# A change to a kernel

A Trainium2 kernel in raw Bass for eight cores. Each change is traced through the code before it is run; then its result is given, and at the end why.

## The inputs

From the reference program:

~~~python
kernel_name = 'mk_flamingo_gated_d1_seqx_r4_c58f4e'
~~~

The reference program's inputs, by name, type and shape, before any split over the cores:

~~~text
x: float32 [4, 1024, 256]
ctx_1024: float32 [4, 77, 256]
mask_BxS2_ff1: float32 [4, 77]
g_xattn: float32 [1]
g_ffn: float32 [1]
L0_xattn_wq: float32 [256, 256]
L0_xattn_wk: float32 [256, 256]
L0_xattn_wv: float32 [256, 256]
L0_xattn_ln_gamma: float32 [256]
L0_xattn_ln_beta: float32 [256]
L0_xattn_dense_w: float32 [256, 256]
L0_xattn_dense_b: float32 [256]
L0_ffn_wqkv: float32 [2, 256, 1536]
L0_ffn_q_scale: float32 [2, 64]
L0_ffn_k_scale: float32 [2, 64]
L0_ffn_wo: float32 [2, 512, 256]
L0_ffn_ln_g: float32 [2, 256]
L0_ffn_ln_b: float32 [2, 256]
L0_ffn_w1: float32 [2, 256, 1364]
L0_ffn_b1: float32 [2, 1364]
L0_ffn_w2: float32 [2, 682, 256]
L0_ffn_b2: float32 [2, 256]
~~~

## The kernel

This version passes the check below. Parts that the changes do not touch are left out, as marked.

~~~python
from contextlib import ExitStack
import numpy as np
import concourse.bass as bass
from concourse import mybir
from concourse.alu_op_type import AluOpType as ALU
ACT = mybir.ActivationFunctionType
AX = mybir.AxisListType
F32 = mybir.dt.float32
BF16 = mybir.dt.bfloat16
F32R = mybir.dt.float32r
P = 128
D = 256
DC = D // P
NB, S = 4, 1024
CTX = 77
LAYERS = 2
# ... lines 17 to 22 left out
H, HD = 8, 64
INNER = H * HD
# ... lines 25 to 32 left out
T = 6
# ... lines 34 to 40 left out
XG = 2
NXG = QT // XG
W1_PIECES = 4
YG = 2
NYG = T // YG
def position_tables(first_token):
    half = np.arange(0, HD, 2, dtype=np.float32)
# ... lines 48 to 53 left out
    scale = (base[None, :] ** power[:, None]).astype(np.float32)
    scale = np.concatenate([scale, scale], -1)
# ... lines 56 to 78 left out
COL_W = COL["b1"] + LAYERS * 2 * NM
def program(nc, ctx_in, x_seq, x_own, xw_in, dw, rows_in, cols_in, kv_rows_in, wqkv, wo, w1, w2,
            tables_in, masks_in, blocks_in, ident_in, out):
    ctx = ExitStack()
    with ctx:
        place = {"": -(-nc.sbuf_base // 64) * 64}
        def sb(name, shape, dt=F32, over=None, skip=0):
            words = int(np.prod(shape[1:])) * (2 if dt == BF16 else 4) // 4
            place[name] = place[over] + 4 * skip if over else place[""]
            if not over:
                place[""] += -(-words * 4 // 32) * 32
            return nc.alloc_sbuf_tensor_at(name, shape, dt, offset=place[name])
# ... lines 91 to 94 left out
        state = sb("state", [P, T, D])
        x1 = sb("x1", [P, T, D])
        ident = sb("ident", [P, P])
        identb = sb("identb", [P, P], BF16)
        rows = sb("rows", [P, ROW_W])
        cols = sb("cols", [P, COL_W])
        tanh_g = sb("tanh_g", [P, 2])
# ... lines 102 to 116 left out
        tab = sb("tab", [P, LAYERS, T, 2, 2, HD])
        mask_sb = sb("mask_sb", [P, 2, 2, P], BF16)
        XW = T * P + 2
        xT = sb("xT", [P, 2, DC, XW], F32R)
        probs = sb("probs", [P, 2, 4, 2 * P])
        pT = sb("pT", [P, 2, 4, 2, P])
        kH = sb("kH", [P, HP, T, P], F32R)
        spare = sb("spare", [P, HP * T * P])
        kL = sb("kL", [P, HP, T, P], F32R)
        values = sb("values", [P, T, INNER])
        sq = sb("sq", [P, 2, INNER])
        ssum = sb("ssum", [P, 2 * H])
        rn = sb("rn", [P, 2, 2 * H])
        khat = sb("khat", [P, INNER])
        rot = sb("rot", [P, 2, 2, INNER])
        qS = sb("qS", [P, 2, HP, P], F32R)
        negmax = sb("negmax", [P, 2, H])
        rowmax = sb("rowmax", [P, 2, H])
        lsum = sb("lsum", [P, 2, H])
        linv = sb("linv", [P, H])
        linv_wide = sb("linv_wide", [P, INNER], over="spare")
        oraw = sb("oraw", [P, HP, P], over="spare", skip=INNER)
# ... lines 139 to 150 left out
        hid = sb("hid", [P, NM, NMAX], over="values", skip=INNER)
        hidl = sb("hidl", [P, NM, NMAX], F32R, over="hid")
        hidh = sb("hidh", [P, NM, NMAX], F32R, over="probs")
        gel = sb("gel", [P, 2, NMAX], over="probs", skip=NM * NMAX)
        minus_half = sb("minus_half", [P, 8])
        ones = sb("ones", [P, P])
        ps = [ctx.enter_context(nc.psum_tensor(f"ps{i}", [P, 512], F32)) for i in range(8)]
        xw = sb("xw", [P, DC, 3 * D], over="kH", skip=3840)
        dw_sb = sb("dw_sb", [P, DC, D], over="kH", skip=5376)
        kv_rows = sb("kv_rows", [CTX, 2, D], over="kL", skip=QT * D)
        gT = sb("gT", [P, D], over="sq")
        bT = sb("bT", [P, D], over="sq", skip=D)
        blocks = sb("blocks", [P, DC, KVC], over="kL", skip=QT * D + 2 * D)
        kvs = sb("kvs", [P, DC, KVC], over="sq", skip=2 * D)
        cst = sb("cst", [CTX, 2, 6])
        cmv = sb("cmv", [CTX, 2, 2])
        cve = sb("cve", [CTX, 2])
        crs = sb("crs", [CTX, 2])
        xq = sb("xq", [P, QT, D], over="kL")
        xT_all = sb("xT_all", [P, DC, S], over="probs")
        qn = sb("qn", [P, 2 * XG, D], over="onorm")
# ... lines 172 to 177 left out
        ctx_sb = sb("ctx_sb", [CTX, D], over="kH", skip=3328)
# ... lines 179 to 183 left out
        st_of, mv_of, ve_of, rs_of, nm_of = (
# ... lines 185 to 187 left out
        d_ctx, d_xw, d_rows, d_cols, d_own, d_dense, d_blocks, d_small, d_attn_w, d_output_w, d_tab, d_ffn_w, d_out = sems(
            "d_ctx d_xw d_rows d_cols d_own d_dense d_blocks d_small d_attn_w d_output_w d_tab d_ffn_w d_out")
        d_xq = [sem(f"d_xq{k}") for k in range(NXG)]
        d_xkv = sem("d_xkv")
        d_kv_rows = sem("d_kv_rows")
        d_ident = sem("d_ident")
        d_tab1 = sem("d_tab1")
        d_shifted = [sem(f"d_shifted{t}") for t in range(T)]
        consts_set, vp_ones, column_zeroed, tanh_done, folded, tab_ready = sems(
            "consts_set vp_ones column_zeroed tanh_done folded tab_ready")
        attn_hi, attn_lo, attn_lo_pool, w1_rounded, w1_split, w2_rounded, w2_split = sems(
            "attn_hi attn_lo attn_lo_pool w1_rounded w1_split w2_rounded w2_split")
        ctxT_ps, ctxT_ready, means_set, weights_mean, wq_centred, ctx_projected, ctx_stats, ctx_moments, ctx_var, ctx_rstd, ctx_normed, ctx_features = sems(
            "ctxT_ps ctxT_ready means_set weights_mean wq_centred ctx_projected ctx_stats ctx_moments ctx_var ctx_rstd ctx_normed ctx_features")
        key_values_ps, key_values_ready = sems("key_values_ps key_values_ready")
        st_done, mv_done, ve_done, rs_done, std_inverted, normed = (
# ... lines 204 to 206 left out
        beta_added, xT_ps, xT_ready, queries_ps, xqT_ps, relu_ready, qprime_ready, attended, dense_b_set = sems(
            "beta_added xT_ps xT_ready queries_ps xqT_ps relu_ready qprime_ready attended dense_b_set")
        z_sums_ready, z_ready, att_ready, attT_ps, attT_ready, dense_done, y_centred, x1_ready, x_ready = sems(
            "z_sums_ready z_ready att_ready attT_ps attT_ready dense_done y_centred x1_ready x_ready")
        halo_normed, ones_set, x1_gated, tab1_ready = sems("halo_normed ones_set x1_gated tab1_ready")
        hT_ps, hT_ready, hTlo_ready, v_proj, k_proj, q_proj, v_ready = sems(
            "hT_ps hT_ready hTlo_ready v_proj k_proj q_proj v_ready")
        k_squared, k_summed, k_clipped, k_inverted = sems("k_squared k_summed k_clipped k_inverted")
        q_squared, q_summed, q_clipped, q_inverted = sems("q_squared q_summed q_clipped q_inverted")
# ... lines 216 to 238 left out
        def row(name, width, at=0, parts=P):
            return rows[0:parts, ROW[name] + at:ROW[name] + at + width]
        def col(name, at=0, width=1, parts=P):
            return cols[0:parts, COL[name] + at:COL[name] + at + width]
# ... lines 243 to 245 left out
            return ps[5] if t else ps[0]
        def kT_bank(t):
# ... lines 248 to 253 stand in the diff
            return ps[4 + k % 2]
        def xqT_bank(k):
# ... lines 256 to 275 left out
        def _(sp):
            x_view = x_seq.rearrange("(a i m) d -> i a m d", i=2, m=QT)
            def load_x(k):
                for i in range(2):
                    sp.dma_start(xq[i * P // 2:(i + 1) * P // 2, k * XG:(k + 1) * XG, :], x_view[i, :, k * XG:(k + 1) * XG, :])\
                      .then_inc(d_xq[k], 16)
# ... lines 282 to 298 stand in the diff
                sp.dma_start(wo_in, wo[l].rearrange("(c p) n -> p c n", p=P)).then_inc(d_output_w, 16)
            def load_ffn_weights(l):
                sp.dma_start(w1_in, w1[l].rearrange("(c p) n -> p c n", p=P)).then_inc(d_ffn_w, 16)
                sp.dma_start(w2_in[0:MC, 0:NM - 1, :], w2[l][0:MC * (NM - 1), :].rearrange("(m p) n -> p m n", p=MC))\
                  .then_inc(d_ffn_w, 16)
                sp.dma_start(w2_in[0:MW[-1], NM - 1, :], w2[l][MC * (NM - 1):HID, :]).then_inc(d_ffn_w, 16)
            def load_shifted(l, t):
                half = slice(P, D)
                sp.wait_ge(x_attn, q_before(l, t) + 1)
                if l:
                    sp.wait_ge(hn_ready, q_before(l - 1, t) + 1)
                sp.dma_start(shifted[1:P - 1, t, :], state[0:P - 2, t, half]).then_inc(d_shifted[t], 16)
# ... lines 311 to 316 stand in the diff
            sp.dma_start(tab[:, 1, :, :, :, :], tables_in).then_inc(d_tab1, 16)
            for l in range(LAYERS):
                for t in range(1, T):
                    load_shifted(l, t)
                    if t == T - 3 and l + 1 < LAYERS:
                        sp.wait_ge(q_proj, q_before(l, T - 1) + 1)
                        load_qkv_weights(l + 1)
                if l + 1 < LAYERS:
                    load_output_weights(l + 1)
                    sp.wait_ge(x_ready, T + OWN * (l + 1))
                    load_ffn_weights(l + 1)
            out_view = out.rearrange("(w p) d -> p w d", p=P)
            for t in range(1, T):
                sp.wait_ge(summed_out, t)
                sp.dma_start(out_view[:, t - 1, :], x1[:, t, :]).then_inc(d_out, 16)
            sp.wait_ge(d_out, 16 * OWN)
        @block.gpsimd
        def _(pool):
# ... lines 335 to 337 left out
            pool.memset(f32(xT[:, 1, 1, 0:1]), 0.0).then_inc(column_zeroed, 1)
            pool.memset(minus_half[:, :], -0.5).then_inc(consts_set, 1)
            pool.wait_ge(consts_set, 1)
            def inverse_std(t, k, done):
                pool.wait_ge(ve_done[t], k + 1)
                pool.tensor_tensor(rs_of[t, k][:, :], ve_of[t, k][:, :], minus_half[:, 0:NORM_TILES[t][0]], ALU.pow)\
                    .then_inc(done, 1)
            def rstd_and_shift(t, k):
                inverse_std(t, k, std_inverted[t])
# ... lines 347 to 373 stand in the diff
                pool.tensor_tensor(rn[:, t % 2, c], ssum[:, c], minus_half[:, 0:H], ALU.pow).then_inc(inverted, 1)
            def invert_k(l, t):
                invert_norms(t, kv_before(l, t), 0, k_clipped, k_inverted)
            def invert_q(l, t):
                invert_norms(t, q_before(l, t), 1, q_clipped, q_inverted)
            def rotate_keys(l, t):
# ... lines 380 to 382 left out
                src = khat[:, :].rearrange("p (h d) -> p h d", h=H)
# ... lines 384 to 387 left out
                for a in range(2):
                    ins = pool.tensor_tensor(
                        dst[:, :, 1 - a, :], src[:, :, a, :],
                        tab[:, l, t:t + 1, 1, 1, a * 32:a * 32 + 32].to_broadcast((P, H, 32)), ALU.mult)
                ins.then_inc(k_prod, 1)
            def split_w1(l, piece, pieces):
                width = DC * 2 * HID // pieces
                part = slice(piece * width, (piece + 1) * width)
# ... lines 396 to 412 left out
            def group_rstd(l, g):
                n = len(GROUPS[g])
                pool.wait_ge(ffn_var, l * NG + g + 1)
                pool.tensor_tensor(frs[:, 0:n], fve[:, 0:n], minus_half[:, 0:n], ALU.pow).then_inc(ffn_rstd, 1)
# ... lines 417 to 420 left out
            def add_b2(l, g):
                for t in GROUPS[g]:
# ... lines 423 to 425 left out
                    pool.tensor_tensor(state[:, t, :], state[:, t, :], row("b2", D, l * D), ALU.add).then_inc(b2_added, 1)
            def split_hid(l, g):
                width = len(GROUPS[g]) * P
                for m in range(NM):
                    pool.wait_ge(hid_hi, (l * NG + g) * NM + m + 1)
# ... lines 431 to 449 stand in the diff
                for t in range(1, T):
                    if t == T - 1:
                        group_rstd(l, 0)
                    if t > 1 or l:
# ... lines 454 to 463 stand in the diff
                    if t == 4:
                        split_w2(l)
# ... lines 466 to 478 left out
        def _(act):
            def copy_ctxT():
                act.wait_ge(ctxT_ps, 1)
                act.activation(ctxT[:, :, 0:CTX], ps[6][:, 0:D].rearrange("p (c t) -> p c t", c=DC)[:, :, 0:CTX],
                               ACT.Copy).then_inc(ctxT_ready, 1)
            def normalise(t, k, src, dst):
                for j in range(NORM_TILES[t][0]):
                    act.wait_ge(rs_done[t], k + 1)
                    act.activation(dst(j), src(j), ACT.Identity, bias=nm_of[t, k][:, j:j + 1],
                                   scale=rs_of[t, k][:, j:j + 1]).then_inc(normed[t], 1)
            def x_in(k):
                act.wait_ge(xT_ps, k + 1)
                act.activation(xT_all[:, :, k * XG * P:(k + 1) * XG * P], xT_bank(k)[:, :].rearrange("p (c t) -> p c t", c=DC),
                               ACT.Copy).then_inc(xT_ready, 1)
            def q_in(k):
                normalise("lnq", k, lambda j: ps[k][:, j * D:(j + 1) * D], lambda j: qn[:, k % 2 * XG + j, :])
            def q_out(k):
                act.wait_ge(xqT_ps, k + 1)
                act.wait_ge(d_cols, 16)
                for c in range(DC):
                    act.activation(qTs[:, c, k * XG:(k + 1) * XG, :],
                                   xqT_bank(k)[:, c * D:(c + 1) * D].rearrange("p (j t) -> p j t", j=XG),
                                   ACT.Relu, bias=col("q_beta", c), scale=col("q_gamma", c)).then_inc(relu_ready, 1)
            def round_attn(l):
                act.wait_ge(d_attn_w, (l + 1) * 16)
                for loaded, hi, _ in attn_parts()[0:3]:
                    act.activation(hi, loaded, ACT.Copy).then_inc(attn_hi, 1)
            def round_output(l):
                act.wait_ge(d_output_w, (l + 1) * 16)
# ... lines 508 to 527 stand in the diff
                act.wait_ge(attT_ps, n + 1)
                act.activation(attT[:, :, 4 * n:4 * n + 4, :],
                               att_bank(n)[:, :].rearrange("p (h i a) -> p i h a", h=4, i=2), ACT.Copy).then_inc(attT_ready, 1)
            def inner_input(k):
                for j in range(YG):
                    t = k * YG + j
# ... lines 534 to 547 stand in the diff
                act.wait_ge(k_summed, n)
                act.wait_ge(k_proj, n + 1)
                act.activation(sq[:, 0, :], k_bank(t)[:, :], ACT.Square).then_inc(k_squared, 1)
            def square_q(l, t):
                n = q_before(l, t)
                act.wait_ge(q_summed, n)
                act.wait_ge(q_prod, n + 1)
                act.activation(sq[:, 1, :], ps[4][:, :], ACT.Square).then_inc(q_squared, 1)
            def copy_v(l, t):
                act.wait_ge(v_proj, kv_before(l, t) + 1)
                act.activation(values[:, value_slot(l, t), :], v_bank(t)[:, :], ACT.Copy).then_inc(v_ready, 1)
            def round_q(l, t):
                act.wait_ge(qT_ps, q_before(l, t) + 1)
                act.activation(qS[:, 0, :, :], ps[4][:, :].rearrange("p (h t) -> p h t", h=HP), ACT.Copy).then_inc(q_hi, 1)
            def round_k(l, t):
                act.wait_ge(kT_ps, kv_before(l, t) + 1)
                act.activation(kH[:, :, t, :], kT_bank(t)[:, :].rearrange("p (h t) -> p h t", h=HP), ACT.Copy)\
                   .then_inc(k_hi, 1)
            def exps(l, t, a):
                n = q_before(l, t)
                act.wait_ge(pT_ps, 2 * n)
                for i in range(4):
                    h = 4 * a + 2 * (i % 2) + i // 2
                    act.wait_ge(bias_ready, 4 * n + 2 * a + i // 2 + 1)
                    act.activation(probs[:, a, i, :], ps[2 * a + i // 2][:, (i % 2) * D:(i % 2 + 1) * D], ACT.Exp,
                                   scale=rn[:, t % 2, H + h:H + h + 1], bias=negmax[:, t % 2, h:h + 1],
                                   accum_out=lsum[:, t % 2, h:h + 1]).then_inc(exped, 1)
            def copy_pT(l, t, a):
# ... lines 576 to 578 left out
                for i in range(2):
                    ins = act.activation(pT[:, a, 2 * i:2 * i + 2, :, :],
                                         ps[2 * a + i][:, :].rearrange("p (h b q) -> p h b q", h=2, b=2), ACT.Copy)
                ins.then_inc((pTA_ready, pTB_ready)[a], 1)
            def copy_o(l, t):
# ... lines 584 to 586 left out
                act.activation(oraw[:, :, :], ps[7][:, :].rearrange("p (h t) -> p h t", h=HP), ACT.Copy).then_inc(o_copied, 1)
            def step(l, t):
                if t > 1:
                    copy_o(l, t - 1)
                exps(l, t, 0)
                square_k(l, t + 1)
# ... lines 593 to 598 stand in the diff
                round_q(l, t + 1)
                round_k(l, t + 1)
                if t + 2 < T:
                    copy_v(l, t + 2)
            def copy_hnT(l, g):
                act.wait_ge(expanded, (l * NG + g) * 2 * NM)
                for c in range(DC):
                    act.wait_ge(hnT_ps, (l * NG + g) * DC + (DC if g == 0 else c + 1))
                    act.activation(hnT[:, c, 0:group_width(g)], hnT_bank(g, c), ACT.Identity,
                                   bias=col("ln", l * 2 * DC + DC + c), scale=col("ln", l * 2 * DC + c)).then_inc(hnT_ready, 1)
            def gelu(l, g, m):
                act.wait_ge(expanded, (l * NG + g) * 2 * NM + 2 * m + (2 if g == 0 else 1))
                act.wait_ge(hid_ready, (l * NG + g) * NM + (m - 1 if m else 0))
                act.activation(gel[0:MW[m], m % 2, 0:group_width(g)], hidden_bank(g, m, 0)[0:MW[m]], ACT.Gelu,
                               bias=col("b1", l * 2 * NM + NM + m, parts=MW[m])).then_inc(gelu_ready, 1)
            act.preload_act_table_set("natural_log_exp_and_others")
# ... lines 615 to 639 stand in the diff
                copy_hnT(l, 0)
                exps(l, T - 1, 0)
# ... lines 642 to 663 left out
        def _(pe):
# ... lines 665 to 670 left out
            def transposes_context():
                pe.wait_ge(d_ident, 16)
                pe.wait_ge(d_ctx, 16)
                for c in range(DC):
                    mm = pe.transpose(ps[6][:, c * P:c * P + CTX], ctx_sb[:, c * P:(c + 1) * P], ident[0:CTX, 0:CTX])
                mm.then_inc(ctxT_ps, 1)
# ... lines 677 to 686 left out
            def project_context():
                pe.wait_ge(ctxT_ready, 1)
                pe.wait_ge(d_xkv, 16)
                for c in range(DC):
                    mm = pe.matmul(ps[6][0:CTX, :], ctxT[:, c, 0:CTX], xw[:, c, D:3 * D], start=(c == 0), stop=(c == DC - 1))
                mm.then_inc(ctx_projected, 1)
            def key_values():
                pe.wait_ge(ctx_features, 2)
                for c in range(DC):
                    mm = pe.matmul(ps[6][:, c * KVC:(c + 1) * KVC], kp[:, c * P:(c + 1) * P], vp[:, c, :],
                                   start=True, stop=True)
                mm.then_inc(key_values_ps, 1)
            def queries(k):
                pe.wait_ge(wq_centred, 1)
                pe.wait_ge(xT_ready, k + 1)
                for j in range(XG):
                    for c in range(DC):
                        mm = pe.matmul(ps[k][:, j * D:(j + 1) * D], xT_all[:, c, (k * XG + j) * P:(k * XG + j + 1) * P],
                                       wq_c[:, c, :], start=(c == 0), stop=(c == DC - 1))
                mm.then_inc(queries_ps, 1)
            def transposes_q(k):
                pe.wait_ge(*((relu_ready, DC * (k - 1)) if k > 1 else (xT_ready, k + XG + 1)))
                for j in range(XG):
                    pe.wait_ge(normed["lnq"], XG * k + j + 1)
                    for c in range(DC):
                        mm = pe.transpose(xqT_bank(k)[:, c * D + j * P:c * D + (j + 1) * P],
                                          qn[:, k % 2 * XG + j, c * P:(c + 1) * P], ident[:, :])
                mm.then_inc(xqT_ps, 1)
# ... lines 715 to 730 left out
            def set_dense_b(k):
                pe.wait_ge(d_rows, 16)
                for t in range(k * YG, (k + 1) * YG):
                    pe.matmul(y_bank(t), ident[:, :], row("dense_b", D), start=(t % YG == 0), stop=False)
            def dense():
                heads = P // ROWS_OF_HEAD
                pe.wait_ge(d_dense, 16)
                for t in range(T):
                    pe.wait_ge(attT_ready, t // 2 + 1)
                    for c in range(DC):
                        mm = pe.matmul(y_bank(t),
                                       attT[:, c, t * heads:(t + 1) * heads, :].rearrange("p h a -> p (h a)"),
                                       dw_sb[:, c, :], start=False, stop=(c == DC - 1 and t % YG == YG - 1))
# ... lines 744 to 761 stand in the diff
            transposes_q(3)
# ... lines 763 to 772 left out
            def transpose_h(l, t, after, count):
                pe.wait_ge(x_ready, inputs_ready(l, t))
# ... lines 775 to 781 stand in the diff
                for c in range(DC):
                    at = t * P + 1 - c
                    for n, (a, b) in enumerate(HALF_SPLIT):
                        mm = pe.matmul(bank[:, :], xT[:, a, c, at:at + P], wqkv_s[b][:, c, i * INNER:(i + 1) * INNER],
                                       start=(c == n == 0), stop=(c == DC - 1 and n == 2))
                mm.then_inc(done, 1)
# ... lines 788 to 799 left out
            def transpose_q(l, t):
                pe.wait_ge(q_prod, q_before(l, t) + 1)
                pe.wait_ge(q_squared, q_before(l, t) + 1)
                transpose_rotated(l, 0, ps[4], qT_ps)
# ... lines 804 to 909 left out
            def contract(l, g, j):
                t = GROUPS[g][j]
                for m in range(NM):
                    pe.wait_ge(hid_lo, (l * NG + g) * NM + m + 1)
                    for k, (a, b) in enumerate(HALF_SPLIT):
                        mm = pe.matmul(output_bank(t), (hidh, hidl)[a][0:MW[m], m, j * P:(j + 1) * P],
# ... lines 916 to 932 stand in the diff
                for t in range(1, T - 1):
# ... lines 934 to 991 left out
        def _(dve):
# ... lines 993 to 1023 left out
            def context_stats():
                dve.wait_ge(ctx_projected, 1)
                for i in range(2):
                    dve.bn_stats(cst[:, i, :], ps[6][0:CTX, i * D:(i + 1) * D]).then_inc(ctx_stats, 1)
                dve.wait_ge(ctx_stats, 2)
                for i in range(2):
                    dve.bn_aggr(cmv[:, i, :], cst[:, i, :]).then_inc(ctx_moments, 1)
                dve.wait_ge(ctx_moments, 2)
                dve.tensor_scalar(cve[:, :], cmv[:, :, 1], EPS6, None, ALU.add).then_inc(ctx_var, 1)
            def context_centred():
                dve.wait_ge(d_kv_rows, 16)
                for i in range(2):
                    dve.scalar_tensor_tensor(out=kvh[:, i, :], in0=ps[6][0:CTX, i * D:(i + 1) * D], scalar=cmv[:, i, 0:1],
                                             in1=kv_rows[:, 0, :], op0=ALU.subtract, op1=ALU.mult).then_inc(ctx_normed, 1)
            def context_features():
                dve.wait_ge(ctx_rstd, 1)
                dve.wait_ge(ctx_normed, 2)
                for i in range(2):
                    dve.scalar_tensor_tensor(out=kvh[:, i, :], in0=kvh[:, i, :], scalar=crs[:, i:i + 1],
                                             in1=kv_rows[:, 1, :], op0=ALU.mult, op1=ALU.add).then_inc(ctx_normed, 1)
                dve.wait_ge(d_cols, 16)
                dve.wait_ge(ctx_normed, 4)
                dve.tensor_scalar(kp[:, :], kvh[:, 0, :], 0.0, EPS6, ALU.max, ALU.add).then_inc(ctx_normed, 1)
                em = col("mask", parts=CTX)
                dve.wait_ge(vp_ones, 1)
                dve.tensor_scalar(vp[:, :, 0:P], kvh[:, 1, :].rearrange("p (c e) -> p c e", c=DC), em, None, ALU.mult)\
                   .then_inc(ctx_features, 1)
                dve.wait_ge(ctx_normed, 5)
                dve.tensor_scalar(kp[:, :], kp[:, :], em, None, ALU.mult).then_inc(ctx_features, 1)
            def mask_key_values():
                dve.wait_ge(key_values_ps, 1)
                dve.wait_ge(d_blocks, 16)
                dve.tensor_tensor(kvs[:, :, :], ps[6][:, 0:DC * KVC].rearrange("p (c n) -> p c n", c=DC),
                                  blocks[:, :, :], ALU.mult).then_inc(key_values_ready, 1)
            def add_eps(k):
                dve.wait_ge(relu_ready, DC * (k + 1))
                part = qTs[:, :, XG * k:XG * (k + 1), :]
                dve.tensor_scalar(part, part, EPS6, None, ALU.add).then_inc(qprime_ready, 1)
            def divide(k):
# ... lines 1063 to 1069 left out
                part = zinv[:, XG * k:XG * (k + 1), :]
                dve.reciprocal(part, part).then_inc(z_ready, 1)
                dve.wait_ge(z_ready, k + 1)
                for j in range(XG):
                    n = XG * k + j
                    dve.tensor_tensor(
# ... lines 1076 to 1078 left out
                        ALU.mult).then_inc(att_ready, 1)
            def y_stats(k):
                dve.wait_ge(dense_done, (k + 1) * YG)
                stats("lno", k, lambda j: y_bank(k * YG + j), EPS6)
            def centre(k):
                for j in range(YG):
                    t = k * YG + j
# ... lines 1086 to 1092 stand in the diff
                    t = k * YG + j
                    dve.scalar_tensor_tensor(out=x1[:, t, :], in0=x1[:, t, :], scalar=rs_of["lno", k][:, j:j + 1],
                                             in1=state[:, t, :], op0=ALU.mult, op1=ALU.add).then_inc(x1_ready, 1)
                dve.wait_ge(x1_ready, (k + 1) * YG)
                stats("lnf", k, lambda j: x1[:, k * YG + j, :], EPS5)
            def scale_tables():
                dve.wait_ge(d_tab, 16)
                for i in range(2):
                    scale = row("qk_scale", HD, i * HD).unsqueeze(1)
                    for a in range(2):
                        ins = dve.tensor_tensor(tab[:, 0, :, i, a, :], tab[:, 0, :, i, a, :],
                                                scale.to_broadcast((P, T, HD)), ALU.mult)
                ins.then_inc(tab_ready, 1)
# ... lines 1106 to 1138 stand in the diff
                dve.wait_ge(on_ready, n + 1)
                dve.tensor_copy(oT[:, 0, :, :], onorm[:, :, :]).then_inc(oT_ready, 1)
                dve.wait_ge(oT_ready, n + 1)
                dve.tensor_tensor(oT[:, 1, :, :], onorm[:, :, :], f32(oT[:, 0, :, :]), ALU.subtract).then_inc(oTlo_ready, 1)
            def sum_squares(l, n, half, squared, summed, clipped):
                c = slice(half * H, half * H + H)
                dve.wait_ge(squared, n + 1)
                dve.tensor_reduce(ssum[:, c], sq[:, half, :].rearrange("p (h d) -> p h d", h=H), AX.X, ALU.add)\
                   .then_inc(summed, 1)
                dve.wait_ge(summed, n + 1)
                dve.wait_ge((k_inverted, q_inverted)[half], n)
                dve.tensor_scalar(ssum[:, c], ssum[:, c], 1e-24, (1.0, 1.0 / 64.0)[half], ALU.max, ALU.mult)\
                   .then_inc(clipped, 1)
            def sum_k(l, t):
                sum_squares(l, kv_before(l, t), 0, k_squared, k_summed, k_clipped)
            def sum_q(l, t):
                sum_squares(l, q_before(l, t), 1, q_squared, q_summed, q_clipped)
            def rotate(l, t, i, src, done):
                dve.tensor_tensor(rot[:, i, 0, :].rearrange("p (h d) -> p h d", h=H), src.rearrange("p (h d) -> p h d", h=H),
                                  tab[:, l, t:t + 1, i, 0, :].to_broadcast((P, H, HD)), ALU.mult)
                dst = rot[:, i, 1, :].rearrange("p (h a e) -> p h a e", h=H, a=2)
                src = src.rearrange("p (h a e) -> p h a e", h=H, a=2)
                for a in range(2):
                    ins = dve.tensor_tensor(
                        dst[:, :, 1 - a, :], src[:, :, a, :],
                        tab[:, l, t:t + 1, i, 1, a * 32:a * 32 + 32].to_broadcast((P, H, 32)), ALU.mult)
# ... lines 1165 to 1172 stand in the diff
            def rotate_halo_keys():
                dve.wait_ge(khat_ready, 1)
                rotate(0, 0, 1, khat[:, :], k_prod)
            def normalise_keys(l, t):
                n = kv_before(l, t)
                dve.wait_ge(k_inverted, n + 1)
                dve.wait_ge(k_prod, n)
                dve.tensor_tensor(khat[:, :].rearrange("p (h d) -> p h d", h=H),
                                  k_bank(t)[:, :].rearrange("p (h d) -> p h d", h=H),
                                  rn[:, t % 2, 0:H].unsqueeze(2).to_broadcast((P, H, HD)), ALU.mult).then_inc(khat_ready, 1)
            def split_q(l, t):
                dve.wait_ge(q_hi, q_before(l, t) + 1)
                dve.tensor_tensor(qS[:, 1, :, :], ps[4][:, :].rearrange("p (h t) -> p h t", h=HP), f32(qS[:, 0, :, :]),
                                  ALU.subtract).then_inc(q_lo, 1)
# ... lines 1187 to 1233 left out
            def group_apply(l, g):
# ... lines 1235 to 1237 left out
                for j, t in enumerate(GROUPS[g]):
                    dve.tensor_scalar(hn[:, j, 0:P], state[:, t, 0:P], fmv[:, j, 0:1], frs[:, j:j + 1],
                                      ALU.subtract, ALU.mult)
                    dve.tensor_scalar(hn[:, j, P:D], shifted[:, t, :], fmv[:, j, 0:1], frs[:, j:j + 1],
                                      ALU.subtract, ALU.mult).then_inc(hn_ready, 1)
            def step(l, t):
# ... lines 1244 to 1246 left out
                row_max(l, t, 1)
                if t == T - 2:
# ... lines 1249 to 1254 stand in the diff
                rotate_queries(l, t + 1)
                if t > 1:
                    add_to_state(l, t - 1)
                sum_q(l, t + 1)
# ... lines 1259 to 1283 left out
            def add_output(l, t):
                n = q_before(l, t)
                if l + 1 < LAYERS:
                    dve.wait_ge(b2_added, n + 1)
                    dve.wait_ge(contracted, n + 1)
                    dve.tensor_tensor(state[:, t, :], output_bank(t), state[:, t, :], ALU.add).then_inc(x_ready, 1)
                else:
                    dve.wait_ge(x1_gated, t)
                    dve.wait_ge(contracted, n + 1)
                    dve.scalar_tensor_tensor(out=x1[:, t, :], in0=output_bank(t), scalar=tanh_g[:, 1:2],
                                             in1=x1[:, t, :], op0=ALU.mult, op1=ALU.add).then_inc(summed_out, 1)
            def gate_state(l, t):
                dve.wait_ge(b2_added, q_before(l, t) + 1)
                dve.scalar_tensor_tensor(out=x1[:, t, :], in0=state[:, t, :], scalar=tanh_g[:, 1:2], in1=x1[:, t, :],
                                         op0=ALU.mult, op1=ALU.add).then_inc(x1_gated, 1)
            def split_attn(l, i):
                loaded, hi, lo = attn_parts()[i]
                dve.wait_ge(attn_hi, 4 * l + i + 1)
# ... lines 1302 to 1328 stand in the diff
                    step(l, t)
                t = T - 1
# ... lines 1331 to 1382 left out
def kernel(x, ctx_1024, mask_BxS2_ff1, g_xattn, g_ffn, L0_xattn_wq, L0_xattn_wk, L0_xattn_wv, L0_xattn_ln_gamma,
# ... lines 1384 to 1403 left out
    for core in range(NCORES):
# ... lines 1405 to 1410 left out
        xw = np.concatenate([by_head(np.asarray(w)) for w in (L0_xattn_wq, L0_xattn_wk, L0_xattn_wv)], 1)
        gamma_h, beta_h = by_head(gamma), by_head(beta)
        halo = np.full((P, 1), 1.0 if second else 0.0, np.float32)
# ... lines 1414 to 1433 left out
~~~

## The check

Each version is built for the chip and then run in the instruction-level simulator with its race detector on. The run must end, and the outputs must be finite and agree with the reference within bounds. A version can fail by a data race, a semaphore race, a deadlock, NaN or inf, wrong values, a read of memory that it has not written, or a refusal by the build. The simulator fills memory that was never written with NaN and refuses most reads of bytes that still belong to an earlier tile. The race detector takes semaphore waits and drains, with what follows from them, as order. Queue order serves between TensorE's matmuls and transposes, except in the row-tile case below; on another engine it does not order a compute instruction's write after an earlier compute instruction's read, whatever the distance. It also counts as data races, when nothing orders them, two engines on one PSUM bank and 32-partition quadrant, reads included; two matmuls from different row tiles of one tiling mode into one bank and quadrant; and two Pool instructions in which different Q7 cores both read or both write the same 16 partitions, the cores being counted from each operand's start partition. A wait on an engine's compute instruction covers its earlier compute instructions. Most reads of SBUF or PSUM bytes last written under another tensor's name are refused, padding included.

## Change 1, to the kernel above

~~~diff
--- before.py
+++ after.py
@@ -248,6 +248,8 @@
             return ps[5] if t else ps[2]
         def v_bank(t):
             return ps[6] if t else ps[1]
+        def hT_bank(t):
+            return ps[6] if t else ps[1]
         def linv_bank(t):
             return ps[4] if t + 1 < T else ps[5]
         def xT_bank(k):
@@ -282,17 +284,18 @@
             load_x(0)
             sp.dma_start(ident[:, :], ident_in).then_inc(d_ident, 16)
             sp.dma_start(xw[:, :, 0:D], xw_in[:, :, 0:D]).then_inc(d_xw, 16)
+            sp.dma_start(ctx_sb[:, :], ctx_in).then_inc(d_ctx, 16)
             load_x(1)
-            sp.dma_start(ctx_sb[:, :], ctx_in).then_inc(d_ctx, 16)
+            sp.dma_start(xw[:, :, D:3 * D], xw_in[:, :, D:3 * D]).then_inc(d_xkv, 16)
+            sp.dma_start(kv_rows[:, :, :], kv_rows_in.partition_broadcast(CTX)).then_inc(d_kv_rows, 16)
+            sp.dma_start(cols[:, :], cols_in).then_inc(d_cols, 16)
             load_x(2)
-            sp.dma_start(xw[:, :, D:3 * D], xw_in[:, :, D:3 * D]).then_inc(d_xkv, 16)
             load_x(3)
-            sp.dma_start(cols[:, :], cols_in).then_inc(d_cols, 16)
-            sp.dma_start(kv_rows[:, :, :], kv_rows_in.partition_broadcast(CTX)).then_inc(d_kv_rows, 16)
             sp.dma_start(blocks[:, :, :], blocks_in).then_inc(d_blocks, 16)
             sp.dma_start(rows[:, :], rows_in.partition_broadcast(P)).then_inc(d_rows, 16)
             sp.dma_start(dw_sb[:, :, :], dw.rearrange("(c p) n -> p c n", p=P)).then_inc(d_dense, 16)
-            sp.dma_start(state[:, :, :], x_own.rearrange("(w p) d -> p w d", p=P)).then_inc(d_own, 16)
+            def load_own():
+                sp.dma_start(state[:, :, :], x_own.rearrange("(w p) d -> p w d", p=P)).then_inc(d_own, 16)
             def load_qkv_weights(l):
                 sp.dma_start(wqkv_in, wqkv[l].rearrange("(c p) n -> p c n", p=P)).then_inc(d_attn_w, 16)
             def load_output_weights(l):
@@ -311,6 +314,7 @@
                 sp.dma_start(shifted[P - 1:P, t, :], state[P - 2:P - 1, t, half]).then_inc(d_shifted[t], 16)
                 sp.dma_start(shifted[0:1, t, :], state[P - 1:P, t - 1, half]).then_inc(d_shifted[t], 16)
             load_qkv_weights(0)
+            load_own()
             sp.dma_start(tab[:, 0, :, :, :, :], tables_in).then_inc(d_tab, 16)
             load_output_weights(0)
             load_ffn_weights(0)
@@ -347,27 +351,45 @@
                 pool.wait_ge(std_inverted[t], k + 1)
                 pool.tensor_tensor(nm_of[t, k][:, :], nm_of[t, k][:, :], rs_of[t, k][:, :], ALU.mult)\
                     .then_inc(rs_done[t], 1)
+            pool.wait_ge(ctx_var, 1)
+            pool.tensor_tensor(crs[:, :], cve[:, :], minus_half[0:CTX, 0:2], ALU.pow).then_inc(ctx_rstd, 1)
             rstd_and_shift("lnq", 0)
             rstd_and_shift("lnq", 1)
-            pool.wait_ge(ctx_var, 1)
-            pool.tensor_tensor(crs[:, :], cve[:, :], minus_half[0:CTX, 0:2], ALU.pow).then_inc(ctx_rstd, 1)
             rstd_and_shift("lnq", 2)
             rstd_and_shift("lnq", 3)
-            pool.wait_ge(folded, 1)
-            pool.wait_ge(d_own, 16)
-            for t in range(T):
-                pool.tensor_tensor(state[:, t, :], state[:, t, :], bT[:, :], ALU.add).then_inc(beta_added, 1)
+            def add_beta(tiles):
+                pool.wait_ge(folded, 1)
+                pool.wait_ge(d_own, 16)
+                for t in tiles:
+                    pool.tensor_tensor(state[:, t, :], state[:, t, :], bT[:, :], ALU.add).then_inc(beta_added, 1)
+            def scale_tables(l, tiles, done):
+                pool.wait_ge((d_tab, d_tab1)[l], 16)
+                pool.wait_ge(d_rows, 16)
+                for i in range(2):
+                    part = tab[:, l, tiles, i, :, :]
+                    scale = row("qk_scale", HD, (l * 2 + i) * HD).unsqueeze(1).unsqueeze(1)
+                    ins = pool.tensor_tensor(part, part, scale.to_broadcast((P, tiles.stop - tiles.start, 2, HD)), ALU.mult)
+                ins.then_inc(done, 1)
             def split_attn(l, which):
                 for i in which:
                     loaded, hi, lo = attn_parts()[i]
                     pool.wait_ge(attn_hi, 4 * l + i + 1)
                     pool.tensor_tensor(lo, loaded, f32(hi), ALU.subtract).then_inc(attn_lo_pool, 1)
-            split_attn(0, (2, 1, 0))
+            split_attn(0, (1,))
+            add_beta((0, 1))
+            split_attn(0, (0,))
             inverse_std("lno", 0, rs_done["lno"])
+            scale_tables(0, slice(0, 2), tab_ready)
+            inverse_std("lnf", 0, std_inverted["lnf"])
+            pool.wait_ge(std_inverted["lnf"], 1)
+            pool.wait_ge(d_cols, 16)
+            pool.tensor_tensor(rs_of["lnf", 0][:, 0:1], rs_of["lnf", 0][:, 0:1], col("halo"), ALU.mult).then_inc(halo_normed, 1)
+            pool.wait_ge(halo_normed, 1)
+            pool.tensor_tensor(nm_of["lnf", 0][:, :], nm_of["lnf", 0][:, :], rs_of["lnf", 0][:, :], ALU.mult)\
+                .then_inc(rs_done["lnf"], 1)
             inverse_std("lno", 1, rs_done["lno"])
-            rstd_and_shift("lnf", 0)
-            inverse_std("lno", 2, rs_done["lno"])
-            rstd_and_shift("lnf", 1)
+            add_beta((2, 3))
+            split_attn(0, (2,))
             def invert_norms(t, n, half, clipped, inverted):
                 c = slice(half * H, half * H + H)
                 pool.wait_ge(clipped, n + 1)
@@ -431,19 +453,9 @@
                     pool.tensor_tensor(hidl[0:MW[m], m, 0:width], hid[0:MW[m], m, 0:width],
                                        f32(hidh[0:MW[m], m, 0:width]), ALU.subtract).then_inc(hid_lo, 1)
             invert_k(0, 0)
-            rstd_and_shift("lnf", 2)
             invert_k(0, 1)
-            split_attn(0, (3,))
+            rstd_and_shift("lnf", 1)
             pool.wait_ge(ones_set, 1)
-            pool.wait_ge(tab_ready, 1)
-            def scale_tables(l):
-                pool.wait_ge(d_tab1, 16)
-                for i in range(2):
-                    scale = row("qk_scale", HD, (l * 2 + i) * HD).unsqueeze(1)
-                    for a in range(2):
-                        ins = pool.tensor_tensor(tab[:, l, :, i, a, :], tab[:, l, :, i, a, :],
-                                                 scale.to_broadcast((P, T, HD)), ALU.mult)
-                ins.then_inc(tab1_ready, 1)
             for l in range(LAYERS):
                 if l:
                     pool.wait_ge(tab1_ready, 1)
@@ -454,10 +466,14 @@
                         invert_k(l, t)
                     rotate_keys(l, t)
                     invert_q(l, t)
-                    if l and t == 1:
+                    if t == 1:
+                        if l == 0:
+                            scale_tables(0, slice(2, T), tab_ready)
+                            add_beta((4, 5))
+                            inverse_std("lno", 2, rs_done["lno"])
+                            rstd_and_shift("lnf", 2)
+                            scale_tables(1, slice(0, T), tab1_ready)
                         split_attn(l, (3,))
-                    if l == 0 and t == 1:
-                        scale_tables(1)
                     if t in (2, 3):
                         split_w1(l, 2 * t - 4, W1_PIECES)
                         split_w1(l, 2 * t - 3, W1_PIECES)
@@ -508,20 +524,20 @@
                 for loaded, hi, _ in attn_parts()[3:4]:
                     act.activation(hi, loaded, ACT.Copy).then_inc(attn_hi, 1)
             x_in(0)
+            copy_ctxT()
             x_in(1)
-            copy_ctxT()
+            q_in(0)
             x_in(2)
-            q_in(0)
-            x_in(3)
             q_in(1)
             q_out(0)
+            x_in(3)
             q_in(2)
             q_out(1)
+            act.wait_ge(d_rows, 16)
+            act.activation(tanh_g[:, :], row("gates", 2), ACT.Tanh).then_inc(tanh_done, 1)
             q_in(3)
             q_out(2)
             q_out(3)
-            act.wait_ge(d_rows, 16)
-            act.activation(tanh_g[:, :], row("gates", 2), ACT.Tanh).then_inc(tanh_done, 1)
             round_attn(0)
             round_output(0)
             for n in range(XHN // 4):
@@ -534,14 +550,10 @@
                     act.wait_ge(rs_done["lnf"], k + 1)
                     ins = act.activation(state[:, t, :], x1[:, t, :], ACT.Identity, bias=nm_of["lnf", k][:, j:j + 1],
                                          scale=rs_of["lnf", k][:, j:j + 1])
-                    if t == 0:
-                        ins.then_inc(halo_normed, 1)
-                        act.wait_ge(halo_normed, 1)
-                        ins = act.activation(state[:, t, :], state[:, t, :], ACT.Copy, scale=col("halo"))
                     ins.then_inc(x_ready, 1)
             def copy_hT(l, t):
                 act.wait_ge(hT_ps, kv_before(l, t) + 1)
-                act.activation(xT[:, 0, :, 1 + t * P:1 + (t + 1) * P], ps[6][:, 0:D].rearrange("p (c t) -> p c t", c=DC),
+                act.activation(xT[:, 0, :, 1 + t * P:1 + (t + 1) * P], hT_bank(t)[:, 0:D].rearrange("p (c t) -> p c t", c=DC),
                                ACT.Copy).then_inc(hT_ready, 1)
             def square_k(l, t):
                 n = kv_before(l, t)
@@ -593,6 +605,8 @@
                 exps(l, t, 1)
                 copy_pT(l, t, 0)
                 copy_pT(l, t, 1)
+                if l == 0 and t == 1:
+                    inner_input(2)
                 square_q(l, t + 1)
                 if t + 2 < T:
                     copy_hT(l, t + 2)
@@ -615,25 +629,26 @@
             inner_input(0)
             copy_hT(0, 0)
             copy_hT(0, 1)
-            act.wait_ge(y_centred, T)
             square_k(0, 0)
+            square_k(0, 1)
+            square_q(0, 1)
+            round_q(0, 1)
             inner_input(1)
+            copy_v(0, 0)
+            copy_v(0, 1)
+            round_k(0, 0)
+            copy_hT(0, 2)
+            round_k(0, 1)
+            copy_v(0, 2)
             for l in range(LAYERS):
                 if l:
                     act.preload_act_table_set("natural_log_exp_and_others")
-                square_k(l, 1)
-                if l == 0:
-                    inner_input(2)
-                    copy_v(l, 0)
-                copy_v(l, 1)
-                if l == 0:
-                    round_k(l, 0)
-                square_q(l, 1)
-                if l == 0:
-                    copy_hT(l, 2)
-                round_q(l, 1)
-                round_k(l, 1)
-                copy_v(l, 2)
+                    square_k(l, 1)
+                    copy_v(l, 1)
+                    square_q(l, 1)
+                    round_q(l, 1)
+                    round_k(l, 1)
+                    copy_v(l, 2)
                 for t in range(1, T - 1):
                     step(l, t)
                 copy_o(l, T - 2)
@@ -744,18 +759,18 @@
                     mm.then_inc(dense_done, 1)
             transposes_x(0)
             mean_of_weights()
+            transposes_context()
             transposes_x(1)
-            transposes_context()
             queries(0)
+            project_context()
+            queries(1)
             transposes_x(2)
-            queries(1)
+            transposes_q(0)
+            queries(2)
             transposes_x(3)
-            project_context()
-            queries(2)
-            transposes_q(0)
+            key_values()
+            transposes_q(1)
             queries(3)
-            transposes_q(1)
-            key_values()
             transposes_q(2)
             pe.wait_ge(key_values_ready, 1)
             attend(0)
@@ -775,7 +790,7 @@
                 if count:
                     pe.wait_ge(after, count)
                 for c in range(DC):
-                    mm = pe.transpose(ps[6][:, c * P:(c + 1) * P], state[:, t, c * P:(c + 1) * P], ident[:, :])
+                    mm = pe.transpose(hT_bank(t)[:, c * P:(c + 1) * P], state[:, t, c * P:(c + 1) * P], ident[:, :])
                 mm.then_inc(hT_ps, 1)
             def project(l, t, i, bank, done):
                 pe.wait_ge(hTlo_ready, kv_before(l, t) + 1)
@@ -916,17 +931,18 @@
                                        w2_s[b][0:MW[m], m, :], start=(m == k == 0), stop=(m == NM - 1 and k == 2))
                 mm.then_inc(contracted, 1)
             transpose_h(0, 0, None, 0)
-            transpose_h(0, 1, hTlo_ready, 1)
-            pe.wait_ge(attn_lo_pool, 3)
+            transpose_h(0, 1, None, 0)
+            pe.wait_ge(attn_lo_pool, 1)
             project_k(0, 0)
             project_k(0, 1)
-            pe.wait_ge(y_centred, T)
+            pe.wait_ge(attn_lo_pool, 2)
             project_q(0, 1)
+            pe.wait_ge(attn_lo_pool, 3)
             project_v(0, 0)
+            transpose_q(0, 1)
             project_v(0, 1)
             transpose_k(0, 0)
             transpose_h(0, 2, v_ready, kv_before(0, 1) + 1)
-            transpose_q(0, 1)
             transpose_k(0, 1)
             project_v(0, 2)
             for l in range(LAYERS):
@@ -1086,7 +1102,7 @@
                     dve.scalar_tensor_tensor(out=x1[:, t, :], in0=y_bank(t), scalar=mv_of["lno", k][:, j, 0:1], in1=gT[:, :],
                                              op0=ALU.subtract, op1=ALU.mult).then_inc(y_centred, 1)
             def residual(k):
-                dve.wait_ge(beta_added, T)
+                dve.wait_ge(beta_added, (k + 1) * YG)
                 dve.wait_ge(rs_done["lno"], k + 1)
                 dve.wait_ge(y_centred, (k + 1) * YG)
                 for j in range(YG):
@@ -1106,33 +1122,32 @@
             x_stats(0)
             centre_weights()
             x_stats(1)
+            context_stats()
             q_stats(0)
+            context_centred()
             q_stats(1)
-            context_stats()
+            context_features()
             x_stats(2)
             q_stats(2)
-            context_centred()
+            mask_key_values()
+            add_eps(0)
             x_stats(3)
-            context_features()
+            add_eps(1)
             q_stats(3)
-            add_eps(0)
-            mask_key_values()
-            add_eps(1)
+            divide(0)
             add_eps(2)
-            divide(0)
+            divide(1)
             add_eps(3)
-            divide(1)
             dve.wait_ge(tanh_done, 1)
             dve.tensor_scalar(gT[:, :], row("gamma", D), tanh_g[:, 0:1], None, ALU.mult)
             dve.tensor_scalar(bT[:, :], row("beta", D), tanh_g[:, 0:1], None, ALU.mult).then_inc(folded, 1)
             divide(2)
             divide(3)
-            scale_tables()
             def split_hT(l, t):
                 n = kv_before(l, t)
                 dve.wait_ge(hT_ready, n + 1)
                 part = slice(1 + t * P, 1 + (t + 1) * P)
-                dve.tensor_tensor(xT[:, 1, :, part], ps[6][:, 0:D].rearrange("p (c t) -> p c t", c=DC),
+                dve.tensor_tensor(xT[:, 1, :, part], hT_bank(t)[:, 0:D].rearrange("p (c t) -> p c t", c=DC),
                                   f32(xT[:, 0, :, part]), ALU.subtract).then_inc(hTlo_ready, 1)
             def split_oT(l, t):
                 n = q_before(l, t)
@@ -1165,8 +1180,7 @@
                 ins.then_inc(done, 1)
             def rotate_queries(l, t):
                 n = q_before(l, t)
-                if l:
-                    dve.wait_ge(tab1_ready, 1)
+                dve.wait_ge(*((tab1_ready, 1) if l else (tab_ready, min(t, 2))))
                 dve.wait_ge(q_proj, n + 1)
                 dve.wait_ge(qT_ps, n)
                 rotate(l, t, 0, ps[4][:, :], q_prod)
@@ -1249,6 +1263,8 @@
                     tile_stats(l, 0, (0, 1))
                     group_var(l, 0)
                 sum_k(l, t + 1)
+                if l == 0 and t == 1:
+                    residual(2)
                 if t > 1:
                     split_oT(l, t - 1)
                 normalise_keys(l, t + 1)
@@ -1302,27 +1318,26 @@
                 dve.tensor_tensor(lo, loaded, f32(hi), ALU.subtract).then_inc(attn_lo, 1)
             y_stats(0)
             centre(0)
+            residual(0)
             y_stats(1)
-            residual(0)
             centre(1)
-            y_stats(2)
             dve.wait_ge(column_zeroed, 1)
             split_hT(0, 0)
+            split_hT(0, 1)
             residual(1)
-            split_hT(0, 1)
-            centre(2)
             sum_k(0, 0)
-            residual(2)
+            sum_k(0, 1)
+            rotate_queries(0, 1)
             normalise_keys(0, 0)
-            sum_k(0, 1)
             rotate_halo_keys()
             normalise_keys(0, 1)
-            rotate_queries(0, 1)
+            sum_q(0, 1)
             split_k(0, 0)
-            sum_q(0, 1)
+            split_q(0, 1)
             split_hT(0, 2)
-            split_q(0, 1)
+            y_stats(2)
             split_k(0, 1)
+            centre(2)
             for l in range(LAYERS):
                 last = l + 1 == LAYERS
                 for t in range(1, T - 1):
~~~

### Trace

1. Hunks, in the diff's order.
 - `hT_bank`: tile 0 in ps[1], other tiles in ps[6].
 - sp: the input DMAs are reordered (ctx_sb, xw, kv_rows, cols). `state` is loaded after the first qkv load.
 - pool start: crs comes first. `add_beta` is split into pairs of tiles reading bT. `scale_tables` moves to pool over tab slices. `split_attn` order becomes 1, 0, 2. The halo factor is folded into rs_of["lnf", 0].
 - pool loop: at l=0, t=1 it gains scale_tables over tiles 2 and up, add_beta((4, 5)), inverse_std lno 2, rstd lnf 2 and `split_attn(0, (3,))`; the layer 1 tables were there before.
 - act: prologue reordered. The Copy by halo is removed. `act.wait_ge(y_centred, T)` before `square_k(0, 0)` is removed. inner_input(2) goes into step(0, 1).
 - pe: prologue reordered. `pe.wait_ge(y_centred, T)` is removed. attn_lo_pool waits become 1, 2, 3. transpose_q comes earlier.
 - dve: prologue reordered. residual waits `(k + 1) * YG`. rotate_queries waits tab_ready. residual(2) moves into step(0, 1). y_stats(2) and centre(2) move to the end of the layer 0 prologue.

2. DMA order and early prologue. ctx_sb sits over kH and has its own semaphore d_ctx; transposes_context waits `d_ctx, 16`. xw's second part has d_xkv, which project_context waits on; kv_rows and cols keep `d_kv_rows` and `d_cols`. `state` has d_own, waited on in add_beta. The move of `load_own()` changes issue time only, and the consumer's full count of 16 remains. On pool, `ctx_var` now precedes the lnq work. DVE produces it in context_stats, after x_stats(1) and before q_stats(0), and it needs ctx_projected, which PE issues after queries(0). Nothing there needs pool's lnq result, so no cycle appears.

3. Tables on pool. `scale_tables(0, slice(0, 2), tab_ready)` gives tab_ready 1; `slice(2, T)` gives 2. rotate_queries(0, 1) waits min(1, 2)=1, and rotate_halo_keys follows it on DVE, so tab tiles 0 and 1 are ordered. From t=2 the wait is 2.
 Does pool's own rotate_keys(0, 2) read tab[:, 0, 2] with nothing after the scaling? Between them `rstd_and_shift("lnf", 2)` issues inverse_std and then `pool.wait_ge(std_inverted[t], k + 1)` with 3. Waiting on that later pool instruction covers the earlier scaling. Closed.
 Operands: part is [P, n, 2, HD] in SBUF, and the broadcast scale is the same shape. Pool may read SBUF, so the memory is legal.

4. Halo. rs_of["lnf", 0] column 0 is multiplied after `std_inverted["lnf"]` reaches 1, then halo_normed 1 is waited on before nm is multiplied by rs. The activation becomes halo·rs·x + nm·halo·rs for tile 0, which matches the former Copy by halo. d_cols is waited on. Values hold.

5. Waits across step(0, 1). DVE's residual(2) waits beta_added 6 and rs_done["lno"] 3. Pool raises these after rotate_keys(0, 1) and invert_q(0, 1), which need khat_ready and q_clipped; DVE raised both in the prologue. Pool's rstd lnf 2 then waits on the statistics of residual(2), and act's inner_input(2) on pool. That chain has no cycle in the printed lines.

6. The removed act wait. What did `act.wait_ge(y_centred, T)` protect? The declarations:
 - `sq = sb("sq", [P, 2, INNER])`, INNER = 512.
 - `gT = sb("gT", [P, D], over="sq")`: words 0..255.
 - `bT = sb("bT", [P, D], over="sq", skip=D)`: words 256..511.
 square_k writes `sq[:, 0, :]`, words 0..511, thus all of gT and bT. In the old code all three centre calls (reading gT) had raised y_centred to 6 before that write. All bT reads were covered too: residual(0) waited beta_added T before centre(2). No hunk moves gT or bT.

7. New order of bT reads against that write. Pool's sequence is split_attn 1, add_beta((0, 1)), split_attn 0, inverse_std lno 0, tables, lnf 0, inverse_std lno 1, then `add_beta((2, 3))`, reading bT.
 Act's sequence is inner_input(0), copy_hT(0, 0), copy_hT(0, 1), square_k(0, 0). The printed waits before the write are:
 - rs_done["lnf"] ≥ 1, raised on pool before add_beta((2, 3));
 - hT_ps ≥ 1 and 2, from transposes that need x_ready of act's own inner_input(0);
 - k_summed ≥ 0 and k_proj ≥ 1.
 k_proj 1 comes from project_k(0, 0). That follows attn_lo_pool ≥ 1, raised by `split_attn(0, (1,))` before any add_beta, and hTlo_ready ≥ 1, raised by split_hT(0, 0).
 Could DVE carry the order? split_hT(0, 0) stands after centre(1) but before `residual(1)`, and residual(1) is the first to wait for beta_added 4. So add_beta((2, 3)) is not covered. add_beta((0, 1)) is, through residual(0). project_k's own wrapper is left out, but nothing printed there orders the second pair. Pool's read of words 256..511 and act's write of them are unordered.

8. Later reads of the same bytes. DVE's centre(2) reads `in1=gT[:, :]` after sum_k(0, 0) has waited on k_squared 1, so those bytes certainly hold squares written as sq. Pool's add_beta((4, 5)) reads bT after invert_k(0, 0), which waits k_clipped 1, and that again follows the square. Both reads come after an overwrite on every schedule, and are reads of bytes last written under another name.

9. kvs occupies words 512..783, which square_q overwrites. Its reader is attend on PE, before the projection of queries whose q_prod precedes square_q. Closed.

10. PSUM. With the PE wait gone, y_bank(4) and y_bank(5) must survive until centre(2), while ps[0], ps[1], ps[2], ps[4], ps[5] and ps[6] are reused. y_bank's lines are left out, so a clash there stays undecided. hT tile 0 in ps[1] is followed by project_v(0, 0), which comes after hTlo_ready 1, so that reuse is ordered.

11. Ranking. The unordered pair of step 7 is met at square_k(0, 0) and exists on every timing, since no wait chain joins the two accesses. The stale reads of step 8 are equally certain but come later: centre(2) is the last DVE call of the prologue, and add_beta((4, 5)) is inside the loop. A detector that orders by waits should speak first at the overwrite of bT. The refusal of a stale read is the second possibility, should the race not be reported before the run stops.

Verdict before the run: it fails with a data race (chance of passing: 3 in 100).

### Result

The version failed with a data race.

~~~text
RaceCondition: Single-core race (core 0)
WRITE(sq_74) without proper synchronization with prior op READ(bT_107) which is Pool instruction #32, but this WRITE is only synchronized with Pool instructions through #29.
Prior Instruction I-341 :  PL TensorTensor out=[dt.float32@state_49_set+768:[[1536, 128], [1, 256]]] in=[dt.float32@state_49_set+768:[[1536, 128], [1, 256]], dt.float32@bT_107_set:[[256, 128], [1, 256]]] op=AluOpType.add  update:S[beta_added]++1
Current Instruction I-671 : ACT Activation wait:S[k_proj]>=1 out=[dt.float32@sq_74_set:[[1024, 128], [1, 512]]] in=[dt.float32@ps0_set:[[512, 128], [1, 512]], 0, 1, 0] func=ActivationFunctionType.Square  update:S[k_squared]++1
~~~

## Trying a fix

Step 7 found this fault: `sq_74` is I-671, `square_k(0, 0)`, waiting `k_proj` 1; `bT_107` is Pool #32 (I-341), tile 3 in `add_beta((2, 3))`, covered only through #29. Step 8's later reads of both names need storage outliving `sq`'s first write.

~~~diff
--- before.py
+++ after.py
@@ -159,6 +159,6 @@
         dw_sb = sb("dw_sb", [P, DC, D], over="kH", skip=5376)
         kv_rows = sb("kv_rows", [CTX, 2, D], over="kL", skip=QT * D)
-        gT = sb("gT", [P, D], over="sq")
-        bT = sb("bT", [P, D], over="sq", skip=D)
+        gT = rows[:, ROW["gamma"]:ROW["gamma"] + D]
+        bT = rows[:, ROW["beta"]:ROW["beta"] + D]
         blocks = sb("blocks", [P, DC, KVC], over="kL", skip=QT * D + 2 * D)
         kvs = sb("kvs", [P, DC, KVC], over="sq", skip=2 * D)
~~~

The folding becomes an in-place scaling of two slices of `rows`, after `tanh_done`, so `sq` no longer overlaps them, late reads keep their values, and SBUF does not grow. The new risk is a left-out reader of the unscaled slices or a left-out tile placed over the old names. The larger risk is a second fault hidden by the first, such as `y_bank(4)` being reused before `centre(2)`. Passing is somewhat more likely than not. Chance of passing: 62 in 100.

The patched version failed with a data race.

~~~text
RaceCondition: Single-core race (core 0)
WRITE(ssum_75) without proper synchronization with prior op READ(ssum_75) which is Pool instruction #34, but this WRITE is only synchronized with Pool instructions through #32.
Prior Instruction I-343 :  PL TensorTensor wait:S[k_clipped]>=1 out=[dt.float32@rn_76_set:[[32, 128], [1, 8]]] in=[dt.float32@ssum_75_set:[[16, 128], [1, 8]], dt.float32@minus_half_101_set:[[8, 128], [1, 8]]] op=AluOpType.pow  update:S[k_inverted]++1
Current Instruction I-3761 : DVE TensorReduce wait:S[k_squared]>=2 out=[dt.float32@ssum_75_set:[[16, 128], [1, 8]]] in=[dt.float32@sq_74_set:[[1024, 128], [64, 8], [1, 64]]] op=AluOpType.add axis=AxisListType.X  update:S[k_summed]++1
~~~

### A second try, on top of the first

The first fault is gone; its cause and patch stand, and a second fault that it hid now shows. Pool #34 (I-343) is `invert_k(0, 0)`, reading `ssum[:, 0:8]` after `k_clipped` 1. I-3761 is the reduce of `sum_k(0, 1)`, waiting `k_squared` 2 and writing the same eight words. In `sum_squares` the wait for `k_inverted` n, here 1, stands after that reduce, so it guards only the clip. The former prologue called `normalise_keys(0, 0)` first, whose wait for `k_inverted` 1 covered the read. The change placed `sum_k(0, 1)` directly behind `sum_k(0, 0)`, leaving DVE ordered with Pool only through #32. One repair is to bring the inversion wait before the first write of `ssum`. Moving it inside `sum_squares` keeps the new call order and puts the same wait first for the query half too.

~~~diff
--- before.py
+++ after.py
@@ -1159,8 +1159,8 @@
                 c = slice(half * H, half * H + H)
                 dve.wait_ge(squared, n + 1)
+                dve.wait_ge((k_inverted, q_inverted)[half], n)
                 dve.tensor_reduce(ssum[:, c], sq[:, half, :].rearrange("p (h d) -> p h d", h=H), AX.X, ALU.add)\
                    .then_inc(summed, 1)
                 dve.wait_ge(summed, n + 1)
-                dve.wait_ge((k_inverted, q_inverted)[half], n)
                 dve.tensor_scalar(ssum[:, c], ssum[:, c], 1e-24, (1.0, 1.0 / 64.0)[half], ALU.max, ALU.mult)\
                    .then_inc(clipped, 1)
~~~

With the wait first, the second reduce follows Pool's `ssum` read, and the clip stays covered as well. Pool reaches `invert_k(0, 0)` on `k_clipped` 1 and earlier results, none needing the second `k_summed`, so no cycle appears; counts are unchanged. Remaining risk is a later ordering fault behind this one, chiefly the `y_bank` reuse that step 10 left undecided, or Pool work now inside the loop. That leaves passing likely but unsure. Chance of passing: 70 in 100.

The patched version passed the check.

The run confirms both repairs together in the simulator; the patched version was not run on a chip. The patch cures both faults. Scaling `rows` in place gives up the overlay on `sq` and the unscaled gamma and beta. The earlier wait keeps each reduce from overlapping the previous inversion of its half. Whether the query half needed the earlier wait rests on left-out lines: neither message names it.

## Why change 1 failed

The deciding rule is the check's: a write must be ordered, by waits or drains and what follows from them, after an earlier read by another engine. Before the change, the `y_centred` wait in front of the square gave that order for `gT`, and for `bT` through the `beta_added` wait of `residual(0)`. The change removed that wait and left `residual(1)`, which comes after `split_hT(0, 0)`, as the first call to wait for `add_beta((2, 3))`.

The second fault falls under the same rule, on one buffer used again: Pool's read of `ssum` has to be awaited before the reduce that rewrites it, and not only before the clip.

A chip could be harmed by either race: engines run independently unless a semaphore orders them, by the Trainium skill's page "Trainium Architecture — The Big Picture".

The trace in hindsight. The forecast was right. Step 7 decided it, and it holds.

Step 8's stale reads are real by the code, though no run reported them; the patched version lacks them, because `gT` and `bT` no longer share bytes with `sq`.

One hazard was passed over: the new order puts `sum_k(0, 1)` directly behind `sum_k(0, 0)`, with no `normalise_keys(0, 0)` between them to wait for Pool's inversion. The run of the first try reported it as a second race.

Step 9's end word 783 rests on the left-out `KVC`, and step 5 on parts of `rotate_keys`. Step 10's doubt about `y_bank` is settled for the simulator by the pass of the patched version.

To carry over. When a change removes a wait and spreads a buffer's readers over time, list every tensor placed over the same bytes and check that each remaining reader is ordered before the overlay's first write. When it reorders calls, check also which wait inside a moved call protected a buffer that the next call rewrites.
